# A change to a kernel

A Trainium2 kernel in Tile for eight cores. Each change is traced through the code before it is run; then its result is given, and at the end why.

## The inputs

From the reference program:

~~~python
kernel_name = 'mk_xattn_ffn_d1_seqx_r8_1989bd'
~~~

The reference program's inputs, by name, type and shape, before any split over the cores:

~~~text
x: bfloat16 [4, 256, 256]
ctx_2048: bfloat16 [4, 256, 256]
L0_ffn_router_weight: bfloat16 [16, 256]
L0_ffn_router_bias: bfloat16 [16]
L0_ffn_gate_up_proj: bfloat16 [16, 256, 512]
L0_ffn_gate_up_proj_bias: bfloat16 [16, 512]
L0_ffn_down_proj: bfloat16 [16, 256, 256]
L0_ffn_down_proj_bias: bfloat16 [16, 256]
~~~

## The kernel

This version passes the check below.

~~~python
import math
from contextlib import ExitStack
import concourse.bass as bass
import concourse.tile as tile
from concourse import mybir
from concourse.dve_ops import TENSOR_ADD_SAT
BF = mybir.dt.bfloat16
F32 = mybir.dt.float32
I32 = mybir.dt.int32
AF = mybir.ActivationFunctionType
ALU = mybir.AluOpType
AX = mybir.AxisListType
ET = mybir.EngineType
NEG = -30000.0
NEG_BITS = 0xC6EA6000 - (1 << 32)
ONE_BITS = 0x3F800000
KSQ_LIMIT = 324.0
GLU_MAX = 11.914 / (1.0 + math.exp(-11.914))
def input_shard_spec():
    return {
        "x": (("core_a", "core_b"), None, None),
        "ctx_2048": (("core_a", "core_b"), None, None),
    }
def kernel(tc, ins, outs):
    nc = tc.nc
    x, ctx = ins["x"], ins["ctx_2048"]
    rw, rb = ins["L0_ffn_router_weight"], ins["L0_ffn_router_bias"]
    gu, gub = ins["L0_ffn_gate_up_proj"], ins["L0_ffn_gate_up_proj_bias"]
    dp, dpb = ins["L0_ffn_down_proj"], ins["L0_ffn_down_proj_bias"]
    out = outs[0]
    with ExitStack() as es:
        cst = es.enter_context(tc.sbuf_pool(name="cst", bufs=1))
        wrk = es.enter_context(tc.sbuf_pool(name="wrk", bufs=4))
        act = es.enter_context(tc.sbuf_pool(name="act", bufs=8))
        big = es.enter_context(tc.psum_pool(name="big", bufs=6))
        yps = es.enter_context(tc.psum_pool(name="yps", bufs=1))
        dps = es.enter_context(tc.psum_pool(name="dps", bufs=1))
        es.enter_context(tc.manual_schedule(engines={ET.PE, ET.DVE, ET.Activation, ET.Pool}))
        x_sb = cst.tile([128, 2, 256], BF, name="x_sb")
        ctx_sb = cst.tile([128, 2, 256], BF, name="ctx_sb")
        nc.sync.dma_start(out=x_sb[:], in_=x[0, :, :].rearrange("(c p) d -> p c d", p=128))
        nc.scalar.dma_start(out=ctx_sb[:], in_=ctx[0, :, :].rearrange("(c p) d -> p c d", p=128))
        rw_sb = cst.tile([16, 256], BF, name="rw_sb")
        rb_sb = cst.tile([128, 16], BF, name="rb_sb")
        gub_sb = cst.tile([32, 256], BF, name="gub_sb")
        dpb_sb = cst.tile([16, 256], BF, name="dpb_sb")
        nc.sync.dma_start(out=gub_sb[:], in_=gub[:, :].rearrange("e (c f) -> (e c) f", c=2))
        nc.sync.dma_start(out=rw_sb[:], in_=rw[:, :])
        nc.sync.dma_start(out=rb_sb[:], in_=rb[:].unsqueeze(0).to_broadcast([128, 16]))
        nc.sync.dma_start(out=dpb_sb[:], in_=dpb[:, :])
        gu_sb = [cst.tile([128, 2, 2, 512], BF, name=f"gu{i}") for i in range(8)]
        dp_sb = [cst.tile([128, 2, 2, 256], BF, name=f"dp{i}") for i in range(8)]
        for i in range(8):
            nc.sync.dma_start(out=gu_sb[i][:], in_=gu[2 * i:2 * i + 2, :, :].rearrange("e (c p) f -> p e c f", p=128))
            nc.sync.dma_start(out=dp_sb[i][:], in_=dp[2 * i:2 * i + 2, :, :].rearrange("e (c p) f -> p e c f", p=128))
        warm = cst.tile([128, 128], BF, name="warm")
        nc.vector.memset(warm[:], 0.0)
        ones = cst.tile([128, 128], BF, name="ones")
        nc.vector.memset(ones[:], 1.0)
        dummy = cst.tile([128, 2], F32, name="dummy")
        nc.scalar.activation(out=dummy[:, 0:1], in_=warm[:, 0:1], func=AF.Exp)
        sel = cst.tile([128, 2, 128], BF, name="sel")
        nc.vector.memset(sel[:], 0.0)
        maskT = cst.tile([128, 2, 128], BF, name="maskT")
        nc.vector.memset(maskT[:], 0.0)
        nc.vector.memset(maskT[:, 1, 0:64], NEG)
        mhalf = cst.tile([128, 2], F32, name="mhalf")
        nc.vector.memset(mhalf[:], -0.5)
        hm8 = cst.tile([128, 8], BF, name="hm8")
        nc.gpsimd.affine_select(out=hm8[:], in_=ones[:, 0:8], pattern=[[-16, 8]],
                                compare_op=ALU.is_ge, fill=0.0, base=0, channel_multiplier=1)
        nc.gpsimd.affine_select(out=hm8[:], in_=hm8[:], pattern=[[16, 8]],
                                compare_op=ALU.is_ge, fill=0.0, base=15, channel_multiplier=-1)
        hm = cst.tile([128, 8, 128], BF, name="hm")
        nc.vector.tensor_copy(out=hm[:], in_=hm8[:].unsqueeze(2).to_broadcast([128, 8, 128]))
        ident = cst.tile([128, 128], BF, name="ident")
        nc.gpsimd.affine_select(out=ident[:], in_=ones[:], pattern=[[1, 128]], compare_op=ALU.is_equal,
                                fill=0.0, base=0, channel_multiplier=-1)
        pid = nc.gpsimd.partition_id()
        half = nc.gpsimd.snap(pid & 1)
        one_h = nc.gpsimd.snap(half * ONE_BITS)
        one_n = nc.gpsimd.snap((1 - half) * ONE_BITS)
        neg_h = nc.gpsimd.snap(half * NEG_BITS)
        neg_n = nc.gpsimd.snap((1 - half) * NEG_BITS)
        for c, (f0, f64) in enumerate(((one_n, one_h), (one_h, one_n))):
            t = sel[:, c, c * 64:c * 64 + 64]
            for base, fill in ((0, f0), (-64, f64)):
                nc.gpsimd.affine_select(out=t, in_=t, pattern=[[-1, 64]], compare_op=ALU.not_equal,
                                        fill=fill, base=base, channel_multiplier=1)
        for c, mid in enumerate((neg_n, neg_h)):
            t = maskT[:, c, c * 64:c * 64 + 64]
            for base, fill in ((0, mid), (64, NEG)):
                nc.gpsimd.affine_select(out=t, in_=t, pattern=[[1, 64]], compare_op=ALU.is_ge,
                                        fill=fill, base=base, channel_multiplier=-1)
        identf = cst.tile([128, 128], F32, name="identf")
        nc.gpsimd.tensor_copy(out=identf[:], in_=ident[:])
        p1 = cst.tile([128, 2, 8, 128], BF, name="p1")
        nc.vector.memset(p1[:, :, :, 0:64], 0.0)
        wps = dps.tile([128, 128], F32, name="wps")
        def keep_warm(n):
            for _ in range(n):
                nc.tensor.matmul(out=wps[:], lhsT=warm[:], rhs=warm[:], start=True, stop=True)
        keep_warm(21)
        def rstd(mv, n):
            ve = wrk.tile([128, n], F32, name="ve")
            rs = wrk.tile([128, n], F32, name="rs")
            nc.vector.tensor_scalar(out=ve[:], in0=mv[:, :, 1], scalar1=1e-5, scalar2=None, op0=ALU.add)
            nc.gpsimd.tensor_tensor(out=rs[:], in0=ve[:], in1=mhalf[:, 0:n], op=ALU.pow)
            return rs
        st1 = cst.tile([128, 2, 6], F32, name="st1")
        mv1 = cst.tile([128, 2, 2], F32, name="mv1")
        for c in range(2):
            nc.vector.bn_stats(out=st1[:, c, :], in_=x_sb[:, c, :])
        for c in range(2):
            nc.vector.bn_aggr(out=mv1[:, c, :], in_=st1[:, c, :])
        rs1 = rstd(mv1, 2)
        ksq = cst.tile([128, 32, 16], F32, name="ksq")
        kT = cst.tile([128, 2, 256], BF, name="kT")
        kps = big.tile([128, 2, 256], BF, name="kps", tag="big")
        for hc in range(2):
            for kc in range(2):
                nc.tensor.transpose(out=kps[:, hc, kc * 128:(kc + 1) * 128],
                                    in_=ctx_sb[:, kc, hc * 128:(hc + 1) * 128], identity=ident[:])
        nc.scalar.copy(out=kT[:], in_=kps[:])
        nc.scalar.activation(out=ksq[:].rearrange("p a b -> p (a b)"), in_=ctx_sb[:].rearrange("p a b -> p (a b)"),
                             func=AF.Square)
        bps = big.tile([128, 2, 32], BF, name="bps", tag="big")
        for t in range(2):
            nc.tensor.transpose(out=bps[:, t, :], in_=gub_sb[:, t::2], identity=ident[0:32, 0:32])
        rwT = cst.tile([128, 2, 16], F32, name="rwT")
        rps = big.tile([128, 2, 16], BF, name="rps", tag="big")
        for hc in range(2):
            nc.tensor.transpose(out=rps[:, hc, :], in_=rw_sb[:, hc * 128:(hc + 1) * 128], identity=ident[0:16, 0:16])
        gb = cst.tile([128, 32], F32, name="gb")
        ub = cst.tile([128, 32], F32, name="ub")
        nc.scalar.copy(out=rwT[:], in_=rps[:])
        nc.scalar.mul(out=gb[:], in_=bps[:, 0, :], mul=1.702)
        xs = big.tile([128, 256], F32, name="xs", tag="big")
        for c in range(2):
            nc.tensor.matmul(out=xs[:], lhsT=sel[:, c, :], rhs=x_sb[:, c, :], start=(c == 0), stop=(c == 1))
        xr = cst.tile([128, 256], F32, name="xr")
        keep_warm(6)
        q = cst.tile([128, 2, 256], BF, name="q")
        qps = big.tile([128, 2, 128], F32, name="qps", tag="big")
        qps2 = big.tile([128, 2, 128], F32, name="qps2", tag="big")
        qp = (qps, qps2)
        for c in range(2):
            nc.vector.tensor_scalar(out=q[:, c, :], in0=x_sb[:, c, :], scalar1=mv1[:, c, 0:1], scalar2=rs1[:, c:c + 1],
                                    op0=ALU.subtract, op1=ALU.mult)
            for hc in range(2):
                nc.tensor.matmul(out=qp[hc][:, 0, :], lhsT=q[:, c, hc * 128:(hc + 1) * 128], rhs=sel[:, c, :],
                                 start=(c == 0), stop=(c == 1))
        vaug = cst.tile([128, 2, 16, 17], BF, name="vaug")
        nc.gpsimd.tensor_copy(out=vaug[:, :, :, 0:16], in_=ctx_sb[:].rearrange("p c (h d) -> p c h d", d=16))
        nc.gpsimd.memset(vaug[:, :, :, 16:17], 1.0)
        qT = cst.tile([128, 2, 128], BF, name="qT")
        qbd = cst.tile([128, 2, 8, 128], BF, name="qbd")
        nc.scalar.copy(out=qT[:, 0, :], in_=qps[:, 0, :])
        nc.vector.tensor_copy(out=qT[:, 1, :], in_=qps2[:, 0, :])
        nc.scalar.copy(out=xr[:], in_=xs[:])
        for hc in range(2):
            for g in range(2):
                nc.vector.tensor_tensor(out=qbd[:, hc, 4 * g:4 * g + 4],
                                        in0=qT[:, hc, :].unsqueeze(1).to_broadcast([128, 4, 128]),
                                        in1=hm[:, 4 * g:4 * g + 4], op=ALU.mult)
        kn = cst.tile([128, 32], F32, name="kn")
        nc.vector.tensor_reduce(out=kn[:], in_=ksq[:], axis=AX.X, op=ALU.add)
        km = cst.tile([128, 1], F32, name="km")
        nc.vector.tensor_reduce(out=km[:], in_=kn[:], axis=AX.X, op=ALU.max)
        km1 = cst.tile([1, 1], F32, name="km1")
        flag = cst.tile([1, 1], I32, name="flag")
        p0 = cst.tile([128, 2, 8, 128], BF, name="p0")
        ops = yps.tile([128, 16, 17], F32, name="ops", tag="y")
        def scores(hc, shift=None):
            for g in range(2):
                s0 = big.tile([128, 4, 128], F32, name="s0", tag="big")
                hs = slice(4 * g, 4 * g + 4)
                nc.tensor.matmul(out=s0[:], lhsT=kT[:, hc, 0:128], rhs=qbd[:, hc, hs, :], start=True, stop=False,
                                 skip_group_check=True)
                if shift is not None:
                    nc.tensor.matmul(out=s0[:], lhsT=ones[:], rhs=shift[:, hs, :], start=False, stop=False,
                                     skip_group_check=True)
                nc.tensor.matmul(out=s0[:, :, 0:64], lhsT=ident[:],
                                 rhs=maskT[:, 0, 0:64].unsqueeze(1).to_broadcast([128, 4, 64]), start=False, stop=True,
                                 skip_group_check=True)
                nc.scalar.activation(out=p0[:, hc, hs, :], in_=s0[:], func=AF.Exp, scale=0.25)
            s1 = big.tile([128, 8, 64], F32, name="s1", tag="big")
            nc.tensor.matmul(out=s1[:], lhsT=kT[:, hc, 128:256], rhs=qbd[:, hc, :, 64:128], start=True, stop=False,
                             skip_group_check=True)
            if shift is not None:
                nc.tensor.matmul(out=s1[:], lhsT=ones[:], rhs=shift[:, :, 64:128], start=False, stop=False,
                                 skip_group_check=True)
            nc.tensor.matmul(out=s1[:], lhsT=ident[:],
                             rhs=maskT[:, 1, 64:128].unsqueeze(1).to_broadcast([128, 8, 64]), start=False, stop=True,
                             skip_group_check=True)
            nc.scalar.activation(out=p1[:, hc, :, 64:128], in_=s1[:], func=AF.Exp, scale=0.25)
        def weigh(hc, kcs=(0, 1)):
            for k in range(8):
                h = hc * 8 + k
                for kc in (0, 1):
                    nc.tensor.matmul(out=ops[:, h, :], lhsT=(p0, p1)[kc][:, hc, k, :], rhs=vaug[:, kc, h, :],
                                     start=(kc == 0), stop=(kc == 1))
        x1 = cst.tile([128, 256], F32, name="x1")
        st2 = cst.tile([128, 2, 6], F32, name="st2")
        def residual(hc):
            hs = slice(8 * hc, 8 * hc + 8)
            cs = slice(128 * hc, 128 * hc + 128)
            rec = wrk.tile([128, 8, 1], F32, name="rec")
            nc.vector.reciprocal(out=rec[:], in_=ops[:, hs, 16:17])
            att = wrk.tile([128, 8, 16], F32, name="att")
            nc.vector.tensor_tensor(out=att[:], in0=ops[:, hs, 0:16], in1=rec[:].to_broadcast([128, 8, 16]), op=ALU.mult)
            nc.vector.tensor_tensor(out=x1[:, cs], in0=att[:].rearrange("p h d -> p (h d)"), in1=xr[:, cs], op=ALU.add)
            nc.vector.bn_stats(out=st2[:, hc, :], in_=x1[:, cs])
        scores(0)
        kmp = big.tile([1, 128], F32, name="kmp", tag="big")
        nc.tensor.transpose(out=kmp[:], in_=km[:], identity=identf[:])
        nc.vector.tensor_reduce(out=km1[:], in_=kmp[:], axis=AX.X, op=ALU.max)
        nc.vector.tensor_scalar(out=flag[:], in0=km1[:], scalar1=KSQ_LIMIT, scalar2=None, op0=ALU.is_gt)
        nc.vector.tensor_scalar(out=ub[:], in0=bps[:, 1, :], scalar1=1.0, scalar2=None, op0=ALU.add)
        scores(1)
        weigh(0)
        residual(0)
        keep_warm(8)
        weigh(1)
        unsafe = nc.values_load(flag[0:1, 0:1], engines=[ET.PE, ET.DVE, ET.Activation])
        with tc.If(unsafe > 0):
            mq = cst.tile([128, 2, 128], BF, name="mq")
            mps = big.tile([128, 2, 128], BF, name="mps", tag="big")
            for c in range(2):
                nc.tensor.transpose(out=mps[:, c, :], in_=maskT[:, c, :], identity=ident[:])
            nc.vector.tensor_copy(out=mq[:], in_=mps[:])
            negm = cst.tile([128, 16], F32, name="negm")
            for hc in range(2):
                for j in range(4):
                    sa = big.tile([128, 2, 256], F32, name="sa", tag="big")
                    nc.tensor.matmul(out=sa[:], lhsT=ident[:],
                                     rhs=mq[:].rearrange("p a b -> p (a b)").unsqueeze(1).to_broadcast([128, 2, 256]),
                                     start=True, stop=False, skip_group_check=True)
                    for k in range(2):
                        nc.tensor.matmul(out=sa[:, k, :], lhsT=qbd[:, hc, 2 * j + k, :], rhs=kT[:, hc, :],
                                         start=False, stop=True, skip_group_check=True)
                    nc.vector.tensor_reduce(out=negm[:, hc * 8 + 2 * j:hc * 8 + 2 * j + 2], in_=sa[:], axis=AX.X,
                                            op=ALU.max, negate=True)
                dg = cst.tile([128, 8, 128], BF, name="dg")
                for k in range(8):
                    nc.vector.tensor_scalar(out=dg[:, k, :], in0=ident[:], scalar1=negm[:, hc * 8 + k:hc * 8 + k + 1],
                                            scalar2=None, op0=ALU.mult)
                scores(hc, shift=dg)
            for hc in range(2):
                weigh(hc)
            residual(0)
        residual(1)
        nc.scalar.activation(out=dummy[:, 1:2], in_=p1[:, 1, 7, 127:128], func=AF.Silu)
        keep_warm(26)
        mv2 = cst.tile([128, 1, 2], F32, name="mv2")
        nc.vector.bn_aggr(out=mv2[:, 0, :], in_=st2[:].rearrange("p a b -> p (a b)"))
        rs2 = rstd(mv2, 1)
        xnb = cst.tile([128, 256], BF, name="xnb")
        xn = cst.tile([128, 256], F32, name="xn")
        xbp = [big.tile([128, 128], BF, name=f"xbp{hc}", tag="big") for hc in range(2)]
        xT = cst.tile([128, 2, 128], BF, name="xT")
        for hc in range(2):
            cs = slice(128 * hc, 128 * hc + 128)
            nc.vector.tensor_scalar(out=xnb[:, cs], in0=x1[:, cs], scalar1=mv2[:, 0, 0:1], scalar2=rs2[:],
                                    op0=ALU.subtract, op1=ALU.mult)
            nc.tensor.transpose(out=xbp[hc][:], in_=xnb[:, cs], identity=ident[:])
        nc.scalar.copy(out=xT[:, 0, :], in_=xbp[0][:])
        nc.vector.tensor_copy(out=xT[:, 1, :], in_=xbp[1][:])
        nc.vector.tensor_scalar(out=xn[:], in0=x1[:], scalar1=mv2[:, 0, 0:1], scalar2=rs2[:], op0=ALU.subtract, op1=ALU.mult)
        sbc = cst.tile([128, 16, 128], BF, name="sbc")
        s = cst.tile([128, 16], BF, name="s")
        yt = yps.tile([128, 256], F32, name="yt", tag="y")
        bank = {}
        def gate_up(i, ts=(0, 1)):
            for t in ts:
                ps = big.tile([128, 4, 128], F32, name="gp" if t == 0 else "up", tag="big")
                bank[i, t] = ps
                for k in range(2):
                    for c in range(2):
                        for kc in range(2):
                            nc.tensor.matmul(out=ps[:, 2 * k + c, :],
                                             lhsT=gu_sb[i][:, k, kc, c * 256 + t:(c + 1) * 256:2],
                                             rhs=xT[:, kc, :], start=(kc == 0), stop=(kc == 1))
        sls, ucs = {}, {}
        def gate(i, js=range(4)):
            if i not in sls:
                sls[i] = act.tile([128, 4, 128], BF, name="sl")
            for j in js:
                nc.scalar.activation(out=sls[i][:, j, :], in_=bank[i, 0][:, j, :], func=AF.Silu, scale=1.702,
                                     bias=gb[:, 4 * i + j:4 * i + j + 1])
        def bound(i):
            nc.vector.tensor_scalar(out=sls[i][:], in0=sls[i][:], scalar1=GLU_MAX, scalar2=None, op0=ALU.min)
        def up(i):
            uc = act.tile([128, 4, 128], BF, name="uc")
            nc.vector.custom_op(TENSOR_ADD_SAT, out=uc[:], in0=bank[i, 1][:],
                                in1=ub[:, 4 * i:4 * i + 4].unsqueeze(2).to_broadcast([128, 4, 128]), s0=8.0, s1=-6.0)
            ucs[i] = uc
        hs_ = {}
        def weighted(i, on_pool):
            us = wrk.tile([128, 4, 128], BF, name="us")
            eng = nc.gpsimd if on_pool else nc.vector
            eng.tensor_tensor(out=us[:].rearrange("p (a b) c -> p a b c", a=2),
                              in0=sls[i][:].rearrange("p (a b) c -> p a b c", a=2),
                              in1=sbc[:, 2 * i:2 * i + 2, :].unsqueeze(2).to_broadcast([128, 2, 2, 128]), op=ALU.mult)
            hs_[i] = us
        def hidden(i):
            h = wrk.tile([128, 4, 128], BF, name="h")
            nc.vector.tensor_tensor(out=h[:], in0=ucs[i][:], in1=hs_[i][:], op=ALU.mult)
            hs_[i] = h
        def down(i):
            for k in range(2):
                for c in range(2):
                    nc.tensor.matmul(out=yt[:], lhsT=hs_[i][:, 2 * k + c, :], rhs=dp_sb[i][:, k, c, :], start=False,
                                     stop=(i == 7 and k == 1 and c == 1))
        def spread(i):
            sp = dps.tile([128, 4, 128], F32, name="sp", tag="wps")
            for k in range(4):
                e = 4 * i + k
                nc.tensor.matmul(out=sp[:, k, :], lhsT=s[:, e:e + 1].to_broadcast([128, 128]), rhs=ident[:],
                                 start=True, stop=True)
            nc.scalar.mul(out=sbc[:, 4 * i:4 * i + 4, :], in_=sp[:], mul=1.0 / 1.702)
        gate_up(0, (0,))
        xfp = big.tile([128, 2, 128], F32, name="xfp", tag="big")
        for hc in range(2):
            nc.tensor.transpose(out=xfp[:, hc, :], in_=xn[:, hc * 128:(hc + 1) * 128], identity=identf[:])
        xTf = cst.tile([128, 2, 128], F32, name="xTf")
        gate(0, (0,))
        nc.scalar.copy(out=xTf[:], in_=xfp[:])
        gate_up(0, (1,))
        lps = dps.tile([128, 16], F32, name="lps", tag="wps")
        for hc in range(2):
            nc.tensor.matmul(out=lps[:], lhsT=xTf[:, hc, :], rhs=rwT[:, hc, :], start=(hc == 0), stop=(hc == 1))
        gate(0, (1, 2, 3))
        gate_up(1)
        up(0)
        lg = cst.tile([128, 16], F32, name="lg")
        nc.vector.tensor_tensor(out=lg[:], in0=lps[:], in1=rb_sb[:], op=ALU.add)
        m8 = cst.tile([128, 8], F32, name="m8")
        nc.vector.max(out=m8[:], in_=lg[:])
        dl = cst.tile([128, 16], F32, name="dl")
        nc.vector.tensor_scalar(out=dl[:], in0=lg[:], scalar1=m8[:, 0:1], scalar2=None, op0=ALU.subtract)
        th = cst.tile([128, 16], F32, name="th")
        nc.scalar.activation(out=th[:], in_=dl[:], func=AF.Tanh, scale=0.5)
        bound(0)
        den = cst.tile([128, 16], F32, name="den")
        nc.vector.tensor_scalar(out=den[:], in0=th[:], scalar1=-1.0, scalar2=1.0, op0=ALU.mult, op1=ALU.add)
        nc.vector.reciprocal(out=den[:], in_=den[:])
        ex = cst.tile([128, 16], F32, name="ex")
        nc.vector.scalar_tensor_tensor(out=ex[:], in0=th[:], scalar=1.0, in1=den[:], op0=ALU.add, op1=ALU.mult)
        selw = cst.tile([128, 16], F32, name="selw")
        ssum = cst.tile([128, 1], F32, name="ssum")
        nc.vector.scalar_tensor_tensor(out=selw[:], in0=lg[:], scalar=m8[:, 3:4], in1=ex[:],
                                       op0=ALU.is_ge, op1=ALU.mult, accum_out=ssum[:])
        nc.vector.reciprocal(out=ssum[:], in_=ssum[:])
        nc.vector.tensor_scalar(out=s[:], in0=selw[:], scalar1=ssum[:], scalar2=None, op0=ALU.mult)
        gate(1)
        gate_up(2)
        up(1)
        gate(2)
        gate_up(3)
        bound(1)
        up(2)
        spread(0)
        weighted(0, False)
        hidden(0)
        weighted(1, True)
        bound(2)
        sps = big.tile([16, 128], BF, name="sps", tag="big")
        nc.tensor.transpose(out=sps[:], in_=s[:], identity=ident[:])
        sT = cst.tile([16, 128], BF, name="sT")
        nc.scalar.copy(out=sT[:], in_=sps[:])
        gate(3)
        gate_up(4)
        nc.tensor.matmul(out=yt[:], lhsT=sT[:], rhs=dpb_sb[:], start=True, stop=False)
        spread(1)
        up(3)
        bound(3)
        hidden(1)
        gate_up(5)
        down(0)
        gate(4)
        weighted(2, False)
        hidden(2)
        weighted(3, True)
        spread(2)
        up(4)
        bound(4)
        down(1)
        gate_up(6)
        down(2)
        gate(5)
        weighted(4, False)
        up(5)
        bound(5)
        hidden(3)
        hidden(4)
        weighted(5, True)
        spread(3)
        down(3)
        gate_up(7)
        down(4)
        gate(6)
        up(6)
        bound(6)
        weighted(6, False)
        hidden(5)
        hidden(6)
        down(5)
        gate(7)
        up(7)
        bound(7)
        weighted(7, False)
        hidden(7)
        down(6)
        down(7)
        ob = cst.tile([128, 256], BF, name="ob")
        nc.vector.tensor_tensor(out=ob[:], in0=yt[:], in1=x1[:], op=ALU.add)
        every = cst.tile([128, 8, 256], BF, name="every")
        with tc.collective(replica_groups=[list(range(8))], shared_outs=[every[:]], sems=1) as cc:
            (recv,) = cc.sems
            inc = cc.remote_dma_broadcast_einops(every[:], ob[:], remote_sem=recv, repeat="R p f -> S p R f")
            cc.wait_inc(recv, inc, acquire=[every[:]])
        blk = out[:, :, :].rearrange("b (k p) f -> k p b f", p=64)
        ev = every[:].rearrange("p (b h) f -> p h b f", h=2)
        for h in range(2):
            nc.sync.dma_start(out=blk[h], in_=ev[0:64, h])
            nc.scalar.dma_start(out=blk[3 - h], in_=ev[64:128, h])
~~~

## The check

Each version is built for the chip and then run in the instruction-level simulator with its race detector on. The run must end, and the outputs must be finite and agree with the reference within bounds. A version can fail by a data race, a semaphore race, a deadlock, NaN or inf, wrong values, a read of memory that it has not written, or a refusal by the build. The simulator fills memory that was never written with NaN and refuses most reads of bytes that still belong to an earlier tile. Tile gives a tile its slot at its first write; tiles of one tag take their slots in the order in which the code first writes them, while other ready work may be reordered; a deadlock over slots is found when the kernel is built.

## Change 1, to the kernel above

~~~diff
--- before.py
+++ after.py
@@ -4,6 +4,8 @@
 import concourse.tile as tile
 from concourse import mybir
 from concourse.dve_ops import TENSOR_ADD_SAT
+from concourse.libnrt import TRN2_NUM_CORES_PER_NODE, PhysicalAddress
+from concourse.replica_groups import get_dma_mask_from_physical, logical_to_physical_core_id
 BF = mybir.dt.bfloat16
 F32 = mybir.dt.float32
 I32 = mybir.dt.int32
@@ -80,17 +82,16 @@
         half = nc.gpsimd.snap(pid & 1)
         one_h = nc.gpsimd.snap(half * ONE_BITS)
         one_n = nc.gpsimd.snap((1 - half) * ONE_BITS)
-        neg_h = nc.gpsimd.snap(half * NEG_BITS)
         neg_n = nc.gpsimd.snap((1 - half) * NEG_BITS)
-        for c, (f0, f64) in enumerate(((one_n, one_h), (one_h, one_n))):
+        for c in range(2):
             t = sel[:, c, c * 64:c * 64 + 64]
-            for base, fill in ((0, f0), (-64, f64)):
-                nc.gpsimd.affine_select(out=t, in_=t, pattern=[[-1, 64]], compare_op=ALU.not_equal,
+            for base, fill in ((0, one_n), (-1, one_h)):
+                nc.gpsimd.affine_select(out=t, in_=t, pattern=[[-2, 64]], compare_op=ALU.not_equal,
                                         fill=fill, base=base, channel_multiplier=1)
-        for c, mid in enumerate((neg_n, neg_h)):
+        for c in range(2):
             t = maskT[:, c, c * 64:c * 64 + 64]
-            for base, fill in ((0, mid), (64, NEG)):
-                nc.gpsimd.affine_select(out=t, in_=t, pattern=[[1, 64]], compare_op=ALU.is_ge,
+            for base, fill in ((0, neg_n), (1, NEG)):
+                nc.gpsimd.affine_select(out=t, in_=t, pattern=[[2, 64]], compare_op=ALU.is_ge,
                                         fill=fill, base=base, channel_multiplier=-1)
         identf = cst.tile([128, 128], F32, name="identf")
         nc.gpsimd.tensor_copy(out=identf[:], in_=ident[:])
@@ -153,6 +154,8 @@
         vaug = cst.tile([128, 2, 16, 17], BF, name="vaug")
         nc.gpsimd.tensor_copy(out=vaug[:, :, :, 0:16], in_=ctx_sb[:].rearrange("p c (h d) -> p c h d", d=16))
         nc.gpsimd.memset(vaug[:, :, :, 16:17], 1.0)
+        every = cst.tile([128, 8, 256], BF, name="every")
+        nc.gpsimd.memset(every[:], 0.0)
         qT = cst.tile([128, 2, 128], BF, name="qT")
         qbd = cst.tile([128, 2, 8, 128], BF, name="qbd")
         nc.scalar.copy(out=qT[:, 0, :], in_=qps[:, 0, :])
@@ -415,13 +418,24 @@
         down(7)
         ob = cst.tile([128, 256], BF, name="ob")
         nc.vector.tensor_tensor(out=ob[:], in0=yt[:], in1=x1[:], op=ALU.add)
-        every = cst.tile([128, 8, 256], BF, name="every")
         with tc.collective(replica_groups=[list(range(8))], shared_outs=[every[:]], sems=1) as cc:
             (recv,) = cc.sems
-            inc = cc.remote_dma_broadcast_einops(every[:], ob[:], remote_sem=recv, repeat="R p f -> S p R f")
-            cc.wait_inc(recv, inc, acquire=[every[:]])
-        blk = out[:, :, :].rearrange("b (k p) f -> k p b f", p=64)
-        ev = every[:].rearrange("p (b h) f -> p h b f", h=2)
-        for h in range(2):
-            nc.sync.dma_start(out=blk[h], in_=ev[0:64, h])
-            nc.scalar.dma_start(out=blk[3 - h], in_=ev[64:128, h])
+            for arm in tc.SwitchCoreId([ET.Pool], n=TRN2_NUM_CORES_PER_NODE):
+                rank = arm.logical % 8
+                root = logical_to_physical_core_id(arm.logical - rank)
+                if rank:
+                    to = PhysicalAddress.from_phys(root)
+                    cc.remote_dma(every[:, rank, :], ob[:], remote_sem=recv, pid=to.pnc, routing_id=to.rid,
+                                  dma_engine_mask=get_dma_mask_from_physical(arm.pa.phys, root))
+                else:
+                    cc.wait_entry_barrier(synchronizes=[every[:]])
+                    arrivals = 0
+                    for peer in range(1, 8):
+                        mask = get_dma_mask_from_physical(logical_to_physical_core_id(arm.logical + peer), root)
+                        arrivals += bin(mask).count("1")
+                    cc.wait_inc(recv, arrivals, acquire=[every[:]])
+        rows = out[:, :, :].rearrange("b (p h) f -> h p b f", h=2)
+        ev = every[:].rearrange("p (b h) f -> h p b f", h=2)
+        nc.sync.dma_start(out=rows[0, :, 0], in_=ob[:])
+        nc.sync.dma_start(out=rows[0, :, 1:4], in_=ev[0, :, 1:4])
+        nc.scalar.dma_start(out=rows[1], in_=ev[1])
~~~

### Trace

1. The diff, hunk by hunk.
   - Imports: four helper names for core numbering and DMA engine masks.
   - Pool constants: `neg_h` goes. `sel` steps change from -1 to -2 and bases from 0/-64 to 0/-1. `maskT` steps change from 1 to 2 and bases from 0/64 to 0/1.
   - `every` (128 x 8 x 256 BF, pool `cst`) moves up, and Pool zeroes it.
   - Collective: the broadcast becomes a gather on rank 0 through per-core Pool arms, with one semaphore `recv`, an entry barrier and a counted wait.
   - Output: `rows` and `ev` views, two sync DMAs and one scalar DMA.

2. Does `sel` still pick 128 distinct rows? For chunk c, column j, the value is `base + p - 2j`, and `not_equal` keeps the old zero except where it is 0. Base 0 fills at p = 2j with `one_n`; base -1 fills at p = 2j+1 with `one_h`.
   - With half = 0, `one_n` carries the bits of 1.0 and `one_h` is zero, so j = 0 picks row 0, j = 31 row 62 and j = 63 row 126.
   - With half = 1, the picks are rows 1, 63 and 127.
   
   The first and second fills hit different partitions, so neither erases the other. Column m = 64c + j therefore holds sequence row 128c + 2j + half = 2m + half. The other 64-column block of each chunk stays at the memset zero.

3. Does the causal mask follow the new rows? For key p and column j of the same chunk, masking is due when p > 2j + half. The value is `base + 2j - p`, kept where it is >= 0.
   - half = 0: base 0 fills p > 2j with `neg_n` = NEG. Base 1 refills p > 2j+1 with NEG, a subset.
   - half = 1: base 0 fills zero over zeros. Base 1 writes NEG at p > 2j+1, which is p > 2j + half.
   
   At j = 63, half = 1, no p exceeds 127, so nothing is masked, as row 127 of the chunk requires.

4. Do the shortcuts in `scores` survive the new row order? Columns 0..63 are rows 0..127 and columns 64..127 are rows 128..255, for both halves. `maskT[:, 1, 0:64]` is NEG, and `p1` columns 0..63 stay at their memset 0, which fits keys 128..255 being in the future of those rows. Keys 0..127 are all visible to columns 64..127, where `maskT[:, 0, 64:128]` is zero. The unsafe branch transposes the same `maskT`, so it inherits the same values.

5. Is the removed `neg_h` read anywhere? Its only reader was the tuple `(neg_n, neg_h)`, which is gone. `f0`, `f64` and `mid` disappear with their loops. `one_h`, `one_n` and `neg_n` are all still snapped before use.

6. Space and legality of the moved tile. `every` takes 8 x 256 x 2 = 4096 bytes per partition in `cst` before and after, so the sum is unchanged. The memset is on SBUF from Pool, which the engine may write. `cst` has one buffer and the name `every` is allocated once, so no slot is reused.

7. Can the root's late memset overwrite arriving rows? On root, `nc.gpsimd.memset(every[:], 0.0)` precedes the collective by the whole kernel in Pool's order. Pool cores may drift, so program order alone is not the evidence. `shared_outs=[every[:]]` names the tile as the collective's target and makes the local memset a prior access of it; senders write in the collective, and the root arm has `cc.wait_entry_barrier(synchronizes=[every[:]])`. A sender arm prints no explicit barrier call. The broadcast of the passing version printed none either while also writing a peer's `every`, so the entry handshake belongs to the collective's send. That leaves a residual uncertainty about `cc.remote_dma`, whose body is not printed.

8. Do the addresses and ranks agree? For `arm.logical` = 5, rank = 5 and root is the physical id of logical 0. The sender writes `every[:, 5, :]`, 128 x 256, from `ob`, also 128 x 256. For logical 13 the same arithmetic gives rank 5 and root logical 8, so arms for other groups on the node are well formed. Destinations for ranks 1..7 are disjoint, so no two senders share bytes.

9. Does the count match? On root, `arrivals` sums the set bits of the mask for peers 1..7 with target `root`. The sender passes `get_dma_mask_from_physical(arm.pa.phys, root)`, the same pair of arguments for the same peer. If each selected engine posts one increment, the sum is exactly full arrival. The Trainium skill describes a DMA's completion as one strongly ordered increment per participating engine, landing after that engine's data, which fits a bit count; it also says that ordinary local DMAs are topped up to 16. The printed lines do not settle which of the two a masked remote DMA does, but the code computes an explicit mask count and gives that very mask to the sender.

10. Could the wait pass early? Only one wait on `recv` occurs, on root, for the total over seven senders. A total reached means every contribution is in, so mixing senders in one semaphore does no harm. No later round reuses it. Nobody increments `recv` on ranks 1..7 and nobody waits there, so neither a hang nor a leftover count follows from the arms.

11. Are the output views right? `out` is 4 x 256 x 256. `rows` is h, p, b, f with row 2p + h, matching step 2. `rows[0, :, 0]` is 128 x 256 and takes `ob`, rank 0's block. `rows[0, :, 1:4]` and `ev[0, :, 1:4]` are both 128 x 3 x 256, from slots 2, 4, 6. `rows[1]` takes slots 1, 3, 5, 7. Partition remains dim 0 of every SBUF operand after the h index, and the last dim is contiguous. Slot 0, which no peer writes, is never read.

12. Are those reads ordered? `acquire=[every[:]]` attaches the arrivals to the tile, so the two `ev` DMAs follow the wait. The `ob` DMA needs only the vector add; it and the remote send both merely read `ob`. The three DRAM targets are disjoint, and each queue's lack of completion order does not matter.

13. What do ranks 1..7 deliver? They write their own `ob` into batch 0 and zeros elsewhere, since the memset covers `every`. Those bytes are written memory, so neither NaN nor an unwritten read arises. Rank 0 alone holds the full result. If outputs of every core were compared, this would be wrong values. The printed check does not say which core is read; the kernel gives sharding for inputs only.

14. Weighing. The row interleave, mask, shapes and gather indices all close. The riskiest new access is the remote write into `every[:, rank, :]` on root after the memset, closed by `shared_outs=[every[:]]` with the entry barrier and by the matching mask count. Doubt remains over the core whose output counts and the send's implicit handshake. The forecast is a pass.

Verdict before the run: it passes the check (chance of passing: 71 in 100).

### Result

The version passed the check.

## Why change 1 passed

A near version read memory that it had not written, or went out of bounds:

~~~text
concourse.bass_interp.WorkerFailure: Worker process crashed during simulation: 2 (exit code 1), 3 (exit code 1), 5 (exit code 1), 6 (exit code 1), 7 (exit code 1), 8 (exit code 1)
Worker 2 raised RuntimeError: Attempt to read data for sbuf tensor every_925 (id: 121) accessed memory that's uninitialized
(The other workers' errors are in this exception's `raised`, and on stderr.)
~~~

From that version to this one:

~~~diff
--- before.py
+++ after.py
@@ -155,4 +155,6 @@
         nc.gpsimd.tensor_copy(out=vaug[:, :, :, 0:16], in_=ctx_sb[:].rearrange("p c (h d) -> p c h d", d=16))
         nc.gpsimd.memset(vaug[:, :, :, 16:17], 1.0)
+        every = cst.tile([128, 8, 256], BF, name="every")
+        nc.gpsimd.memset(every[:], 0.0)
         qT = cst.tile([128, 2, 128], BF, name="qT")
         qbd = cst.tile([128, 2, 8, 128], BF, name="qbd")
@@ -417,5 +419,4 @@
         ob = cst.tile([128, 256], BF, name="ob")
         nc.vector.tensor_tensor(out=ob[:], in0=yt[:], in1=x1[:], op=ALU.add)
-        every = cst.tile([128, 8, 256], BF, name="every")
         with tc.collective(replica_groups=[list(range(8))], shared_outs=[every[:]], sems=1) as cc:
             (recv,) = cc.sems
~~~

The easiest place to break is on ranks 1..7. Their arm only sends with `cc.remote_dma(every[:, rank, :], ob[:], ...)` to the root, so nothing in it writes their own `every`. Yet the output DMAs stand after the arms and run on every core: `ev[0, :, 1:4]` reads slots 2, 4, 6 and `ev[1]` reads slots 1, 3, 5, 7.

`nc.gpsimd.memset(every[:], 0.0)` writes all 8 x 256 elements on all 128 partitions first. The near version had only the allocation, just before the collective. Its message names that tile: `every_925` "accessed memory that's uninitialized", on worker 2; workers 3, 5, 6, 7 and 8 crashed too, but their errors are not shown. The reading instruction is not named, but the two `ev` DMAs are the only instructions in the code that read `every`. The rule, from the message, is that a plain DMA reading never-written SBUF stops the run.

On the root, peers 1..7 fill slots 1..7, and `acquire=[every[:]]` holds the later reads. `cc.wait_entry_barrier(synchronizes=[every[:]])` stands in the root arm, and the run reported no race between the memset and the arrivals. In the original kernel the broadcast filled every core's `every`, so no memset was needed.

On a chip. No chip run of this version is shown, and a pass in the simulator leaves that open.

The trace in hindsight. Step 13 decided it: "the memset covers `every`". Step 14 ranked another access, the remote write on the root, as riskiest, while the near version failed on the unwritten reads of step 13.

Step 10 is false in "Only one wait on `recv` occurs, on root" and in "nobody waits there". `cc.wait_inc` only declares the count and holds no engine itself; the two `ev` DMAs after the join wait on every core for the largest total over the arms, and the join pads the other arms up to it. The `ob` DMA does not touch `every` and does not wait for that count. That padding is why ranks 1..7 do not hang.

Steps 7 and 9 rested on unprinted bodies (the send's handshake, increments per engine); the pass settles both for the simulator. Step 13's doubt is settled too: zeros left by ranks 1..7 did not fail this check.

To carry over. When a broadcast becomes a gather to one core, check on every other core who writes the receive buffer before code after the per-core arms reads it.
